# A change to a kernel

A Trainium2 kernel in raw Bass. Each change is traced through the code before it is run; then its result is given, and at the end why.

## The inputs

The reference program's inputs, by name, type and shape:

~~~text
L0_attn_x: float32 [8, 256, 256]
L0_attn_Wq: float32 [256, 2048]
L0_attn_bq: float32 [2048]
L0_attn_Wk: float32 [256, 512]
L0_attn_bk: float32 [512]
L0_attn_Wv: float32 [256, 512]
L0_attn_bv: float32 [512]
L0_attn_Wo: float32 [2048, 256]
L0_attn_bo: float32 [256]
L0_ffn_router_w: float32 [64, 256]
L0_ffn_w1: float32 [64, 96, 256]
L0_ffn_v1: float32 [64, 96, 256]
L0_ffn_w2: float32 [64, 96, 256]
~~~

## The kernel

This version passes the check below. Parts that the changes do not touch are left out, as marked.

~~~python
import concourse.bass as bass
from concourse import mybir
from contextlib import ExitStack, contextmanager
import numpy as np
B, S, D = 8, 256, 256
P = 128
T = B * S
TILES = T // P
KD = D // P
H, DH, KV = 16, 128, 4
G = H // KV
E, TOPK, F, C = 64, 8, 96, 32
EG = 4
GROUPS = E // EG
ROW = D + E
BLOCKS = 4
BT = T // BLOCKS
EPS = 1e-5
SCALE = 1.0 / float(np.sqrt(DH))
LOWEST = -3.0e38
WORK_PER_BLOCK = KV * (G + 1) + KD + KV * 4 + 4
SPLITS = KD + 2 + 2
class Tally:
    def __init__(self, sem):
        self.sem, self.fixed, self.turn = sem, 0, None
    def add(self, n=1):
        self.fixed += n
        return self.now()
    def now(self, back=0):
        value = self.fixed - back
        return value if self.turn is None else self.turn + value
@contextmanager
def turns(engine, count, rates):
    with engine.Fori(0, count) as i:
        before = [t.fixed for t, _ in rates]
        for t, per in rates:
            t.turn = i * per
        yield i
        for (t, per), was in zip(rates, before):
            assert t.fixed - was == per, (t.fixed - was, per)
    for t, per in rates:
        t.fixed += per * (count - 1)
        t.turn = None
def macaron_kernel(nc, x_in, wq_in, bq_in, wk_in, bk_in, wv_in, bv_in, wo_in, bo_in, router_in, up_in, down_in, out):
    f32, f32r, i32, u32 = mybir.dt.float32, mybir.dt.float32r, mybir.dt.int32, mybir.dt.uint32
    ALU, ACT, AX = mybir.AluOpType, mybir.ActivationFunctionType, mybir.AxisListType
    ds = bass.ds
    table = nc.dram_tensor("token_table", (T + 1, ROW), f32).ap()
    ctx = ExitStack()
    with ctx:
        def sem(name):
            return ctx.enter_context(nc.semaphore(name))
        def sb(stack, name, shape, dt=f32):
            return stack.enter_context(nc.sbuf_tensor(name, shape, dt))
        x = sb(ctx, "x", [P, TILES, D])
        ident = sb(ctx, "ident", [P, P])
# ... lines 57 to 62 left out
        bv = sb(ctx, "bv", [P, KV])
# ... lines 64 to 71 left out
        wq = [sb(ctx, f"wq_{n}", [P, KD, H * DH], f32r) for n in ("hi", "lo")]
        wk = [sb(ctx, f"wk_{n}", [P, KD, KV * DH], f32r) for n in ("hi", "lo")]
        wv = [sb(ctx, f"wv_{n}", [P, KD, KV * DH], f32r) for n in ("hi", "lo")]
        wo = [sb(ctx, f"wo_{n}", [P, H, D], f32r) for n in ("hi", "lo")]
# ... lines 76 to 109 left out
        with ExitStack() as attention:
            xn4 = sb(attention, "xn4", [P, 4, D])
            xT = [sb(attention, f"xT_{n}", [P, KD, BT], f32r) for n in ("hi", "lo")]
            q = [sb(attention, f"q_{n}", [P, 2, G, BT], f32r) for n in ("hi", "lo")]
            k = [sb(attention, f"k_{n}", [P, 2, BT], f32r) for n in ("hi", "lo")]
            v = [sb(attention, f"v_{n}", [P, 4, KV * DH], f32r) for n in ("hi", "lo")]
            probs = sb(attention, "probs", [P, 2, 4, S])
            probsT = [sb(attention, f"probsT_{n}", [P, 2, 2, S], f32r) for n in ("hi", "lo")]
            o = [sb(attention, f"o_{n}", [P, G, 2, S], f32r) for n in ("hi", "lo")]
            yT = sb(attention, "yT", [P, KD, BT])
            negmax = sb(attention, "negmax", [P, 2, 4])
            rowsum = sb(attention, "rowsum", [P, 2, 4])
            rowinv = sb(attention, "rowinv", [P, 2, 4])
        bank = [ctx.enter_context(nc.psum_tensor(f"bank{n}", [P, 512], f32)) for n in range(8)]
        scores_ps, probsT_ps, work_ps, out_ps = bank[0:2], bank[2:4], bank[4:6], bank[6:8]
# ... lines 125 to 173 left out
        xn4_ready = sem("xn4_ready")
        work_ready = sem("work_ready")
        work_high = sem("work_high")
        work_taken = sem("work_taken")
        scores_ready = sem("scores_ready")
        negmax_ready = sem("negmax_ready")
        exp_ready = sem("exp_ready")
        probs_ready = sem("probs_ready")
        probsT_raw = sem("probsT_raw")
        probsT_high = sem("probsT_high")
        probsT_taken = sem("probsT_taken")
        y_raw = sem("y_raw")
        yT_ready = sem("yT_ready")
        y_ready = sem("y_ready")
        y_taken = sem("y_taken")
        attention_done = sem("attention_done")
        def fills(n, last):
            kv, r = divmod(n, 4)
            if last and kv == KV - 1:
                return []
            more = [] if last or n != 11 else [("xT", 0), ("xT", 1)]
            return [[("k", 0), ("q", 0)], [("q", 1), ("q", 2)], [("q", 3)], more][r]
        block = ctx.enter_context(nc.Block())
        @block.sync
        def _(sp):
            for n in range(4):
                sp.dma_start(x[:, 4 * n:4 * n + 4, :],
                             x_in[512 * n:512 * n + 512, :].rearrange("(a p) d -> p a d", p=P)).then_inc(x_loaded[n], 16)
            for dst, src in ((router_w, router_in), (bq, bq_in), (bk, bk_in), (bv, bv_in), (bo, bo_in)):
                sp.dma_start(dst[:], src).then_inc(small_loaded, 16)
            xn_seen, weights_seen = Tally(xn_ready), Tally(weights_ready)
            ups_seen, downs_seen = Tally(up_done), Tally(down_done)
            def load_up(g, slot):
                sp.dma_start(up_w[:, slot, :, :, :], up_in[ds(g * P, P), :].rearrange(
                    "p (j k f) -> p j k f", j=EG, k=KD)).then_inc(up_loaded[slot], 16)
            def load_down(g, slot):
                sp.dma_start(down_w[:, slot, :, :], down_in[ds(g * F, F), :].rearrange(
                    "f (j d) -> f j d", j=EG)).then_inc(down_loaded[slot], 16)
            def expert_layer():
                for g in range(4):
                    load_up(g, g)
                for g in range(2):
                    load_down(g, g)
                rows = table[0:T, :].rearrange("(h p b) e -> h p b e", h=2, p=P)
                for n in range(4):
                    sp.wait_ge(xn_ready, xn_seen.add(4))
                    for half in range(2):
                        sp.dma_start(rows[half, :, 2 * n:2 * n + 2, 0:D],
                                     xn[:, 4 * n + half:4 * n + half + 3:2, :]).then_inc(table_written, 16)
                sp.wait_ge(weights_ready, weights_seen.add())
                for half in range(2):
                    sp.dma_start(rows[half, :, :, D:ROW],
                                 expw[:, half:TILES:2, :]).then_inc(table_written, 16)
                with turns(sp, 3, [(ups_seen, 4), (downs_seen, 4)]) as i:
                    for u in range(4):
                        sp.wait_ge(up_done, ups_seen.add())
                        load_up(i * 4 + u + 4, u)
                        sp.wait_ge(down_done, downs_seen.add())
                        load_down(i * 4 + u + 2, u % 2)
                ups_seen.add(4)
                for u in range(2):
                    sp.wait_ge(down_done, downs_seen.add())
                    load_down(14 + u, u)
                downs_seen.add(2)
            expert_layer()
            sp.wait_ge(attention_done, 1)
            expert_layer()
            final_seen = Tally(x_final)
            final_seen.add(TILES)
            with turns(sp, TILES // 2, [(final_seen, 2)]) as i:
                for u in range(2):
                    sp.wait_ge(x_final, final_seen.add())
                    sp.dma_start(out[ds(i * 2 * P + u * P, P), :],
                                 x[:, ds(i * 2 + u, 1), :].rearrange("p a d -> p (a d)")).then_inc(out_stored, 16)
            sp.wait_ge(out_stored, 16 * TILES)
# ... lines 249 to 263 left out
            def expert_layer():
                for half in range(2):
                    nc.gpsimd.iota(key_i32[64 * half:64 * half + 64, :], pattern=[[-1, 4], [-1024, 2], [-8, P]],
                                    base=T - 4 * half, channel_multiplier=0).then_inc(key_raw, 1)
                    pool.wait_ge(key_raw, raw.add())
                nc.gpsimd.tensor_copy(key_of_column[:], key_i32[:]).then_inc(key_ready, 1)
                pool.wait_ge(top8_ready, tops.add())
                nc.gpsimd.tensor_tensor(expw[:], logits[:], top8[:, :, 0:1].to_broadcast([P, TILES, E]),
                                        ALU.subtract).then_inc(shifted, 1)
                pool.wait_ge(chosen_ready, masks.add())
                pool.wait_ge(exps, exp_seen.add())
                nc.gpsimd.tensor_tensor(
                    expw[:].rearrange("p (h i) e -> p h i e", h=2), expw[:].rearrange("p (h i) e -> p h i e", h=2),
                    chosen[:].rearrange("p i h e -> p h i e"), ALU.mult).then_inc(masked, 1)
                pool.wait_ge(winv_ready, inv.add())
                nc.gpsimd.tensor_tensor(expw[:], expw[:], wsum[:, 1, :].unsqueeze(2).to_broadcast([P, TILES, E]),
                                        ALU.mult).then_inc(weights_ready, 1)
                pool.wait_ge(slot_ready, slot_seen.add(2))
                pool.wait_ge(table_written, written.add(160))
                pool.wait_ge(zero_stored, 16)
                for g in range(GROUPS):
                    if g >= 4:
                        pool.wait_ge(gathered[g % 4], arrived[g % 4].now())
                    nc.gpsimd.indirect_dma_start(
                        out=slots[:, g, :], out_offset=None, in_=table[:, :],
                        in_offset=bass.IndirectOffsetOnAxis(ap=slot_index[:, g:g + 1], axis=0),
                    ).then_inc(gathered[g % 4], 16)
                    arrived[g % 4].add(16)
# ... lines 292 to 322 left out
        def _(act):
# ... lines 324 to 329 left out
            def slot_step(s, parity, nxt, cur, prev):
# ... lines 331 to 337 left out
                if cur:
                    act.wait_ge(up_done, up_seen.add())
                    nc.scalar.activation(gate[:, parity, :], bank[2 + parity][:, 0:F], ACT.Silu).then_inc(gate_ready, 1)
                if prev:
                    act.wait_ge(weight_ready, weight_seen.add())
                    act.wait_ge(down_done, down_seen.add())
                    nc.scalar.activation(y_parts[:, ds(s - 1, 1), 0, :].rearrange("p a d -> p (a d)"), bank[7 - parity][:, 0:D],
                                         ACT.Identity, scale=slot_weight[:, ds(s - 1, 1)]).then_inc(y_high, 1)
            def expert_layer():
                deviations()
                with turns(nc.scalar, 4, [(xnT_seen, 2), (logits_seen, 1)]) as i:
                    for pair in range(2):
                        act.wait_ge(xnT_raw, xnT_seen.add())
                        nc.scalar.copy(xnT[:, pair].rearrange("p t k c -> p (t k c)"), bank[pair][:]).then_inc(xnT_ready, 1)
                    act.wait_ge(logits_raw, logits_seen.add())
                    nc.scalar.copy(logits[:, ds(i * 4, 4), :].rearrange("p t e -> p (t e)"),
                                   bank[2][:, 0:4 * E]).then_inc(logits_ready, 1)
                act.wait_ge(shifted, shift_seen.add())
                nc.scalar.activation(expw[:], expw[:], ACT.Exp).then_inc(exps, 1)
                act.wait_ge(slotsT_raw, sT_seen.add())
                nc.scalar.copy(slotsT[:, 0, :, :].rearrange("p k t -> p (k t)"), bank[0][:, 0:KD * P]).then_inc(slotsT_ready, 1)
                slot_step(0, 0, True, True, False)
                with turns(nc.scalar, 3, [(hT_seen, 4), (sT_seen, 4), (up_seen, 4), (weight_seen, 4), (down_seen, 4)]) as i:
                    for u in range(4):
                        slot_step(i * 4 + 1 + u, (1 + u) % 2, True, True, True)
                for s in range(13, GROUPS + 1):
                    slot_step(s, s % 2, s < GROUPS - 1, s < GROUPS, True)
# ... lines 365 to 367 left out
            uses = [0]
            def take_high(dst, bias=None):
                act.wait_ge(work_ready, work_seen.add())
                src = work_ps[uses[0] % 2]
                uses[0] += 1
                src = src[:] if dst.ndim == 2 else src[:].rearrange("p (h s) -> p h s", h=2)
                if bias is None:
                    nc.scalar.copy(dst, src).then_inc(work_high, 1)
                else:
                    nc.scalar.activation(dst, src, ACT.Identity, bias=bias).then_inc(work_high, 1)
            def take_fill(what, n, kv):
                if what == "k":
                    take_high(k[0][:, kv % 2, :], bk[:, kv:kv + 1])
                elif what == "q":
                    take_high(q[0][:, kv % 2, n, :], bq[:, G * kv + n:G * kv + n + 1])
                else:
                    take_high(xT[0][:, n, :])
            def exps_of(n, head):
                act.wait_ge(scores_ready, scores_seen.add())
                act.wait_ge(negmax_ready, max_seen.add())
                for qt in range(2):
                    t = 2 * head + qt
                    nc.scalar.activation(probs[:, n % 2, t, :], scores_ps[head][:, qt * S:qt * S + S], ACT.Exp,
                                         bias=negmax[:, n % 2, t:t + 1],
                                         accum_out=rowsum[:, n % 2, t:t + 1]).then_inc(exp_ready, 1)
            def steps(last):
                for n in range(16):
                    kv, r = divmod(n, 4)
                    bb, hp = divmod(r, 2)
                    for head in range(2):
                        act.wait_ge(probsT_raw, pT_seen.add())
                        nc.scalar.copy(probsT[0][:, head].rearrange("p c s -> p (c s)"),
                                       probsT_ps[head][:]).then_inc(probsT_high, 1)
                    more = list(fills(n, last))
                    for head in range(2):
                        if not (last and n == 15):
                            exps_of(n + 1, head)
                        if more:
                            take_fill(*more.pop(0), (kv + 1) % KV)
                    take_high(o[0][:, 2 * hp:2 * hp + 2, bb, :], bv[:, kv:kv + 1])
                if not last:
                    for t in range(4):
                        take_high(v[0][:, t, :])
                act.wait_ge(y_raw, y_seen.add())
                for d in range(KD):
                    nc.scalar.activation(yT[:, d, :], out_ps[d][:], ACT.Identity, bias=bo[:, d:d + 1]).then_inc(yT_ready, 1)
            act.wait_ge(small_loaded, 80)
            act.wait_ge(bq_scaled, 1)
            deviations()
            for n in range(KD):
                take_fill("xT", n, 0)
            for t in range(4):
                take_high(v[0][:, t, :])
            for what, n in [("k", 0)] + [("q", g) for g in range(G)]:
                take_fill(what, n, 0)
            for head in range(2):
                exps_of(0, head)
            with turns(nc.scalar, BLOCKS - 1, [(work_seen, WORK_PER_BLOCK), (pT_seen, 32), (scores_seen, 32),
                                               (max_seen, 32), (y_seen, 1)]):
                steps(False)
            steps(True)
            expert_layer()
        @block.vector
        def _(dve):
            linked = Tally(link)
            def tie(ins):
                ins.then_inc(link, 1)
                dve.wait_ge(link, linked.add())
            nc.vector.sem_inc(down_free, 2)
            tie(nc.vector.memset(quadrant[:], 0.0))
# ... lines 438 to 445 left out
            def layer_norm_stats(first):
                for a in range(TILES):
                    if first and a % 4 == 0:
                        dve.wait_ge(x_loaded[a // 4], 16)
                    last = nc.vector.bn_stats(stats[:, a, :], x[:, a, :])
                tie(last)
# ... lines 452 to 458 left out
                tie(nc.vector.scalar_tensor_tensor(var, var, 1.0 / D, gap2, ALU.mult, ALU.add))
                nc.vector.tensor_scalar(var, var, EPS, None, ALU.add).then_inc(var_ready, 1)
                dve.wait_ge(root_ready, roots_seen.add())
                tie(nc.vector.reciprocal(rstd, gap2))
                tie(nc.vector.tensor_tensor(gap2, rstd, rstd, ALU.mult))
# ... lines 464 to 466 left out
            def slot_step(s, parity, u, cur, prev):
                if cur:
                    dve.wait_ge(gathered[u], arrived[u].add(16))
                    tie(nc.vector.tensor_tensor(weight4[:, parity, :], slots[:, ds(s, 1), ds(s + D, EG, step=GROUPS)].rearrange(
                        "p a e -> p (a e)"), quadrant[:], ALU.mult))
                    nc.vector.tensor_reduce(slot_weight[:, ds(s, 1)], weight4[:, parity, :], AX.X, ALU.add).then_inc(weight_ready, 1)
                    dve.wait_ge(gate_ready, gates_seen.add())
                    nc.vector.tensor_tensor(hidden[:, parity, :], gate[:, parity, :], bank[2 + parity][:, F:2 * F],
                                            ALU.mult).then_inc(hidden_ready, 1)
# ... lines 476 to 482 left out
            def expert_layer(first):
# ... lines 484 to 536 left out
                def add(a, u):
                    dve.wait_ge(combined, combined_seen.add())
                    xa = x[:, ds(a, 1), :].rearrange("p a d -> p (a d)")
                    tie(nc.vector.tensor_tensor(xa, xa, bank[u][:, 0:D], ALU.add))
                    nc.vector.tensor_tensor(xa, xa, bank[u][:, D:2 * D], ALU.add).then_inc(x_final, 1)
                mark(0)
                with turns(nc.vector, TILES // 2 - 1, [(linked, 3), (combined_seen, 2)]) as i:
# ... lines 544 to 550 left out
                add(TILES - 1, 1)
                dve.wait_ge(x_final, TILES if first else 2 * TILES)
            def first_keys(n):
                return slot_keys[:, 8 * n:8 * n + 8]
            expert_layer(True)
            dve.wait_ge(small_loaded, 80)
            nc.vector.tensor_scalar(bq[:], bq[:], SCALE, None, ALU.mult).then_inc(bq_scaled, 1)
            dve.wait_ge(bq_scaled, 1)
            high_work, pT_high = Tally(work_high), Tally(probsT_high)
            scores_seen, exp_seen, y_seen = Tally(scores_ready), Tally(exp_ready), Tally(y_ready)
            uses = [0]
            def normalise_tokens(i):
                for t in range(4):
                    a = i * 4 + t if isinstance(i, int) else i * 4 + (t + 4)
                    last = nc.vector.tensor_scalar(xn4[:, t, :], x[:, ds(a, 1), :].rearrange("p a d -> p (a d)"),
                                                   mean[:, ds(a, 1)], rstd[:, ds(a, 1)], ALU.subtract, ALU.mult)
                last.then_inc(xn4_ready, 1)
            def take_low(hi, lo, bias=None):
                dve.wait_ge(work_high, high_work.add())
                src = work_ps[uses[0] % 2]
                uses[0] += 1
                src = src[:] if hi.ndim == 2 else src[:].rearrange("p (h s) -> p h s", h=2)
                if bias is None:
                    nc.vector.tensor_tensor(lo, src, hi.bitcast(f32), ALU.subtract).then_inc(work_taken, 1)
                else:
                    nc.vector.scalar_tensor_tensor(lo, src, bias, hi.bitcast(f32), ALU.add, ALU.subtract).then_inc(work_taken, 1)
            def take_fill(what, n, kv):
                if what == "k":
                    take_low(*[t[:, kv % 2, :] for t in k], bk[:, kv:kv + 1])
                elif what == "q":
                    take_low(*[t[:, kv % 2, n, :] for t in q], bq[:, G * kv + n:G * kv + n + 1])
                else:
                    take_low(*[t[:, n, :] for t in xT])
            def maxima(n):
                for head in range(2):
                    dve.wait_ge(scores_ready, scores_seen.add())
                    nc.vector.reduce_max(negmax[:, n % 2, 2 * head:2 * head + 2],
                                         scores_ps[head][:].rearrange("p (t s) -> p t s", t=2), AX.X,
                                         negate=True).then_inc(negmax_ready, 1)
            def normalise_probs(n):
                dve.wait_ge(exp_ready, exp_seen.add(4))
                tie(nc.vector.reciprocal(rowinv[:, n % 2, :], rowsum[:, n % 2, :]))
                for t in range(4):
                    last = nc.vector.tensor_scalar(probs[:, n % 2, t, :], probs[:, n % 2, t, :],
                                                   rowinv[:, n % 2, t:t + 1], None, ALU.mult)
                last.then_inc(probs_ready, 1)
            def steps(i, last):
                for n in range(16):
                    kv, r = divmod(n, 4)
                    bb, hp = divmod(r, 2)
                    for head in range(2):
                        dve.wait_ge(probsT_high, pT_high.add())
                        nc.vector.tensor_tensor(probsT[1][:, head].rearrange("p c s -> p (c s)"), probsT_ps[head][:],
                                                probsT[0][:, head].rearrange("p c s -> p (c s)").bitcast(f32),
                                                ALU.subtract).then_inc(probsT_taken, 1)
                    if not (last and n == 15):
                        maxima(n + 1)
                    for what, m in fills(n, last):
                        take_fill(what, m, (kv + 1) % KV)
                    if n == 9 and not last:
                        normalise_tokens(i)
                    if not (last and n == 15):
                        normalise_probs(n + 1)
                    take_low(*[t[:, 2 * hp:2 * hp + 2, bb, :] for t in o], bv[:, kv:kv + 1])
                if not last:
                    for t in range(4):
                        take_low(*[w[:, t, :] for w in v])
                for pair in range(2):
                    dve.wait_ge(y_ready, y_seen.add())
                    xa = x[:, ds(i * 4 + 2 * pair, 2), :].rearrange("p t d -> p (t d)")
                    last_add = nc.vector.tensor_tensor(xa, xa, probsT_ps[pair][:], ALU.add)
                    last_add.then_inc(y_taken, 1)
            layer_norm_stats(False)
            dve.wait_ge(weights_split, SPLITS)
            normalise_tokens(0)
            for n in range(KD):
                take_fill("xT", n, 0)
            for t in range(4):
                take_low(*[w[:, t, :] for w in v])
            for what, n in [("k", 0)] + [("q", g) for g in range(G)]:
                take_fill(what, n, 0)
            maxima(0)
            normalise_probs(0)
            with turns(nc.vector, BLOCKS - 1, [(linked, 16), (high_work, WORK_PER_BLOCK), (pT_high, 32),
                                               (scores_seen, 32), (exp_seen, 64), (y_seen, 2)]) as i:
                steps(i, False)
            steps(BLOCKS - 1, True)
            dve.wait_ge(y_taken, 2 * BLOCKS)
            nc.vector.sem_inc(attention_done, 1)
            expert_layer(False)
        @block.tensor
        def _(pe):
# ... lines 643 to 655 left out
            def slot_step(s, parity, nxt, cur, prev):
                if prev:
                    pe.wait_ge(hidden_ready, hidden_seen.add())
                    nc.tensor.transpose(bank[5 - parity][0:F, 0:P], hidden[:, 1 - parity, :], ident[:]).then_inc(hiddenT_raw, 1)
                if nxt:
                    transpose_slots(s + 1, 1 - parity, (s + 1) % 4)
# ... lines 662 to 677 left out
            def expert_layer(first):
                for n in range(4):
# ... lines 680 to 687 left out
                    for pair in range(2):
                        pe.wait_ge(xnT_ready, xnT_seen.add())
                        if pair == 0 and logits_taken.now() > 0:
                            pe.wait_ge(logits_ready, logits_taken.now())
                        for t in range(2):
                            for kd in range(KD):
# ... lines 694 to 709 left out
                for s in range(GROUPS + 1):
                    slot_step(s, s % 2, s < GROUPS - 1, s < GROUPS, s > 0)
                pe.wait_ge(down_free, free_seen.now() + 2)
                with turns(nc.tensor, TILES // 2, [(hot_seen, 2)]) as i:
                    for u in range(2):
# ... lines 715 to 719 left out
            pe.wait_ge(constants, 2)
            pe.wait_ge(small_loaded, 80)
            expert_layer(True)
            taken, xn4_seen, pT_taken = Tally(work_taken), Tally(xn4_ready), Tally(probsT_taken)
            probs_seen, yT_seen, y_out = Tally(probs_ready), Tally(yT_ready), Tally(y_taken)
            uses = [0]
            issued = Tally(work_taken)
            def work():
                if not (issued.turn is None and issued.fixed < 2):
                    pe.wait_ge(work_taken, issued.now(back=1))
                issued.add()
                uses[0] += 1
                return work_ps[(uses[0] - 1) % 2]
            def three(dst, w, m, start, stop):
                mm(dst, w[0], m[0], start=start, stop=False)
                mm(dst, w[0], m[1], start=False, stop=False)
                return mm(dst, w[1], m[0], start=False, stop=stop)
            def project(what, n, kv):
                ps = work()
                if what == "xT":
                    for t in range(4):
                        last = nc.tensor.transpose(ps[:, t * P:t * P + P], xn4[:, t, n * P:n * P + P], ident[:])
                else:
                    w, c = (wk, kv * DH) if what == "k" else (wq, (G * kv + n) * DH)
                    for kd in range(KD):
                        last = three(ps[:], [a[:, kd, c:c + DH] for a in w], [a[:, kd, :] for a in xT], kd == 0, kd == KD - 1)
                last.then_inc(work_ready, 1)
            def project_v():
                for t in range(4):
                    ps = work()
                    for kd in range(KD):
                        last = three(ps[:], [a[:, kd, t * P:t * P + P] for a in xT], [a[:, kd, :] for a in wv], kd == 0, kd == KD - 1)
                    last.then_inc(work_ready, 1)
            def scores(n):
                kv, r = divmod(n % 16, 4)
                bb, hp = divmod(r, 2)
                for head in range(2):
                    for qt in range(2):
                        c = bb * S + qt * P
                        last = three(scores_ps[head][:, qt * S:qt * S + S], [a[:, kv % 2, 2 * hp + head, c:c + P] for a in q],
                                     [a[:, kv % 2, bb * S:bb * S + S] for a in k], True, True)
                    last.then_inc(scores_ready, 1)
            def steps(i, last_block):
                for n in range(16):
                    kv, r = divmod(n, 4)
                    bb, hp = divmod(r, 2)
                    if n == 0:
                        pe.wait_ge(y_taken, y_out.now())
                    pe.wait_ge(probs_ready, probs_seen.add())
                    for head in range(2):
                        for qt in range(2):
                            for c in range(2):
                                last = nc.tensor.transpose(probsT_ps[head][:, c * S + qt * P:c * S + qt * P + P],
                                                           probs[:, n % 2, 2 * head + qt, c * P:c * P + P], ident[:])
                        last.then_inc(probsT_raw, 1)
                    if not (last_block and n == 15):
                        if r == 3:
                            pe.wait_ge(work_taken, issued.now(back=1))
                        scores(n + 1)
                    if n == 11 and not last_block:
                        pe.wait_ge(xn4_ready, xn4_seen.add())
                    for what, m in fills(n, last_block):
                        if n == 12 and what == "k":
                            pe.wait_ge(work_taken, issued.now(back=1))
                        project(what, m, (kv + 1) % KV)
                    if r == 0 and kv > 0:
                        project_out(kv - 1, len(fills(n, last_block)))
                    pe.wait_ge(probsT_taken, pT_taken.add(2))
                    if n == 0:
                        pe.wait_ge(work_taken, issued.now(back=2))
                    ps = work()
                    for c in range(2):
                        last = three(ps[:].rearrange("p (h s) -> p h s", h=2), [a[:, 2 * bb + c, kv * DH:kv * DH + DH] for a in v],
                                     [a[:, :, c, :] for a in probsT], c == 0, c == 1)
                    last.then_inc(work_ready, 1)
                if not last_block:
                    project_v()
                project_out(KV - 1, 0 if last_block else 4)
                yT_seen.add(KD)
                pe.wait_ge(yT_ready, yT_seen.now())
                for pair in range(2):
                    for t in range(2):
                        for d in range(KD):
                            c = (2 * pair + t) * P
                            last = nc.tensor.transpose(probsT_ps[pair][:, t * D + d * P:t * D + d * P + P],
                                                       yT[:, d, c:c + P], ident[:])
                    last.then_inc(y_ready, 1)
                y_out.add(2)
            def project_out(kv, since):
                pe.wait_ge(work_taken, issued.now(back=since))
                for d in range(KD):
                    for g in range(G):
                        last = three(out_ps[d][:], [a[:, G * kv + g, d * P:d * P + P] for a in wo],
                                     [a[:, g, :, :].rearrange("p b s -> p (b s)") for a in o],
                                     kv == 0 and g == 0, kv == KV - 1 and g == G - 1)
                if kv == KV - 1:
                    last.then_inc(y_raw, 1)
            pe.wait_ge(weights_split, SPLITS)
            pe.wait_ge(xn4_ready, xn4_seen.add())
            for n in range(KD):
                project("xT", n, 0)
            pe.wait_ge(work_taken, issued.now())
            project_v()
            for what, n in [("k", 0)] + [("q", g) for g in range(G)]:
                project(what, n, 0)
            pe.wait_ge(work_taken, issued.now())
            scores(0)
            with turns(nc.tensor, BLOCKS - 1, [(issued, WORK_PER_BLOCK), (xn4_seen, 1), (pT_taken, 32), (probs_seen, 16),
                                               (yT_seen, KD), (y_out, 2)]) as i:
                steps(i, False)
            steps(BLOCKS - 1, True)
            expert_layer(False)
def kernel(L0_attn_x, L0_attn_Wq, L0_attn_bq, L0_attn_Wk, L0_attn_bk, L0_attn_Wv, L0_attn_bv, L0_attn_Wo, L0_attn_bo,
           L0_ffn_router_w, L0_ffn_w1, L0_ffn_v1, L0_ffn_w2):
# ... lines 834 to 850 left out
    args = [nc.dram_tensor(n, a.shape, mybir.dt.from_np(a.dtype), kind="ExternalInput").ap() for n, a in arrays.items()]
    result = nc.dram_tensor("out", (T, D), mybir.dt.float32, kind="ExternalOutput").ap()
# ... lines 853 to 856 left out
~~~

## The check

Each version is built for the chip and then run in the instruction-level simulator with its race detector on. The run must end, and the outputs must be finite and agree with the reference within bounds. A version can fail by a data race, a semaphore race, a deadlock, NaN or inf, wrong values, a read of memory that it has not written, or a refusal by the build. The simulator fills memory that was never written with NaN and refuses most reads of bytes that still belong to an earlier tile.

## Change 1, to the kernel above

~~~diff
--- before.py
+++ after.py
@@ -18,7 +18,8 @@
 EPS = 1e-5
 SCALE = 1.0 / float(np.sqrt(DH))
 LOWEST = -3.0e38
-WORK_PER_BLOCK = KV * (G + 1) + KD + KV * 4 + 4
+STEPS = 16
+WORK_PER_BLOCK = KV * (G + 1) + KD + STEPS + 4 + 2
 SPLITS = KD + 2 + 2
 class Tally:
     def __init__(self, sem):
@@ -115,7 +116,7 @@
             v = [sb(attention, f"v_{n}", [P, 4, KV * DH], f32r) for n in ("hi", "lo")]
             probs = sb(attention, "probs", [P, 2, 4, S])
             probsT = [sb(attention, f"probsT_{n}", [P, 2, 2, S], f32r) for n in ("hi", "lo")]
-            o = [sb(attention, f"o_{n}", [P, G, 2, S], f32r) for n in ("hi", "lo")]
+            o = [sb(attention, f"o_{n}", [P, 2, 2, S], f32r) for n in ("hi", "lo")]
             yT = sb(attention, "yT", [P, KD, BT])
             negmax = sb(attention, "negmax", [P, 2, 4])
             rowsum = sb(attention, "rowsum", [P, 2, 4])
@@ -185,14 +186,23 @@
         y_raw = sem("y_raw")
         yT_ready = sem("yT_ready")
         y_ready = sem("y_ready")
-        y_taken = sem("y_taken")
         attention_done = sem("attention_done")
+        def place(n):
+            return n // 4 % KV, n % 4 // 2, n % 2
+        first_fills = ([("xT", h, 0) for h in range(KD)] + [("v", t, 0) for t in range(2)] + [("k", 0, 0)]
+                       + [("q", g, 0) for g in range(G)])
         def fills(n, last):
-            kv, r = divmod(n, 4)
-            if last and kv == KV - 1:
+            if last and n >= 12:
                 return []
-            more = [] if last or n != 11 else [("xT", 0), ("xT", 1)]
-            return [[("k", 0), ("q", 0)], [("q", 1), ("q", 2)], [("q", 3)], more][r]
+            kv = (n // 4 + 1) % KV
+            r = n % 4
+            more = [("k", 0, kv), ("q", 0, kv)] if r == 0 else [("q", r, kv)]
+            if n == 11 and not last:
+                more += [("xT", h, 0) for h in range(KD)]
+            tile = {14: 0, 15: 1, 0: 2, 16: 2, 1: 3}.get(n)
+            if tile is not None:
+                more.append(("v", tile, 0))
+            return more
         block = ctx.enter_context(nc.Block())
         @block.sync
         def _(sp):
@@ -381,7 +391,7 @@
                 elif what == "q":
                     take_high(q[0][:, kv % 2, n, :], bq[:, G * kv + n:G * kv + n + 1])
                 else:
-                    take_high(xT[0][:, n, :])
+                    take_high((xT if what == "xT" else v)[0][:, n, :])
             def exps_of(n, head):
                 act.wait_ge(scores_ready, scores_seen.add())
                 act.wait_ge(negmax_ready, max_seen.add())
@@ -390,42 +400,41 @@
                     nc.scalar.activation(probs[:, n % 2, t, :], scores_ps[head][:, qt * S:qt * S + S], ACT.Exp,
                                          bias=negmax[:, n % 2, t:t + 1],
                                          accum_out=rowsum[:, n % 2, t:t + 1]).then_inc(exp_ready, 1)
-            def steps(last):
-                for n in range(16):
-                    kv, r = divmod(n, 4)
-                    bb, hp = divmod(r, 2)
-                    for head in range(2):
-                        act.wait_ge(probsT_raw, pT_seen.add())
-                        nc.scalar.copy(probsT[0][:, head].rearrange("p c s -> p (c s)"),
-                                       probsT_ps[head][:]).then_inc(probsT_high, 1)
-                    more = list(fills(n, last))
-                    for head in range(2):
-                        if not (last and n == 15):
-                            exps_of(n + 1, head)
-                        if more:
-                            take_fill(*more.pop(0), (kv + 1) % KV)
-                    take_high(o[0][:, 2 * hp:2 * hp + 2, bb, :], bv[:, kv:kv + 1])
-                if not last:
-                    for t in range(4):
-                        take_high(v[0][:, t, :])
+            def output():
                 act.wait_ge(y_raw, y_seen.add())
                 for d in range(KD):
                     nc.scalar.activation(yT[:, d, :], out_ps[d][:], ACT.Identity, bias=bo[:, d:d + 1]).then_inc(yT_ready, 1)
+            def step(n, last=False):
+                kv, bb, hp = place(n)
+                if not (last and n == 15):
+                    for head in range(2):
+                        exps_of(n + 1, head)
+                for head in range(2):
+                    act.wait_ge(probsT_raw, pT_seen.add())
+                    nc.scalar.copy(probsT[0][:, head].rearrange("p c s -> p (c s)"),
+                                   probsT_ps[head][:]).then_inc(probsT_high, 1)
+                if n == STEPS:
+                    output()
+                for job in fills(n, last):
+                    take_fill(*job)
+                take_high(o[0][:, n % 2, :, :], bv[:, kv:kv + 1])
+                if n == STEPS:
+                    uses[0] += 2
             act.wait_ge(small_loaded, 80)
             act.wait_ge(bq_scaled, 1)
             deviations()
-            for n in range(KD):
-                take_fill("xT", n, 0)
-            for t in range(4):
-                take_high(v[0][:, t, :])
-            for what, n in [("k", 0)] + [("q", g) for g in range(G)]:
-                take_fill(what, n, 0)
+            for job in first_fills:
+                take_fill(*job)
             for head in range(2):
                 exps_of(0, head)
-            with turns(nc.scalar, BLOCKS - 1, [(work_seen, WORK_PER_BLOCK), (pT_seen, 32), (scores_seen, 32),
+            step(0)
+            with turns(nc.scalar, BLOCKS - 1, [(work_seen, WORK_PER_BLOCK - 2), (pT_seen, 32), (scores_seen, 32),
                                                (max_seen, 32), (y_seen, 1)]):
-                steps(False)
-            steps(True)
+                for n in range(1, STEPS + 1):
+                    step(n)
+            for n in range(1, STEPS):
+                step(n, last=True)
+            output()
             expert_layer()
         @block.vector
         def _(dve):
@@ -580,7 +589,7 @@
                 elif what == "q":
                     take_low(*[t[:, kv % 2, n, :] for t in q], bq[:, G * kv + n:G * kv + n + 1])
                 else:
-                    take_low(*[t[:, n, :] for t in xT])
+                    take_low(*[t[:, n, :] for t in (xT if what == "xT" else v)])
             def maxima(n):
                 for head in range(2):
                     dve.wait_ge(scores_ready, scores_seen.add())
@@ -594,48 +603,46 @@
                     last = nc.vector.tensor_scalar(probs[:, n % 2, t, :], probs[:, n % 2, t, :],
                                                    rowinv[:, n % 2, t:t + 1], None, ALU.mult)
                 last.then_inc(probs_ready, 1)
-            def steps(i, last):
-                for n in range(16):
-                    kv, r = divmod(n, 4)
-                    bb, hp = divmod(r, 2)
-                    for head in range(2):
-                        dve.wait_ge(probsT_high, pT_high.add())
-                        nc.vector.tensor_tensor(probsT[1][:, head].rearrange("p c s -> p (c s)"), probsT_ps[head][:],
-                                                probsT[0][:, head].rearrange("p c s -> p (c s)").bitcast(f32),
-                                                ALU.subtract).then_inc(probsT_taken, 1)
-                    if not (last and n == 15):
-                        maxima(n + 1)
-                    for what, m in fills(n, last):
-                        take_fill(what, m, (kv + 1) % KV)
-                    if n == 9 and not last:
-                        normalise_tokens(i)
-                    if not (last and n == 15):
-                        normalise_probs(n + 1)
-                    take_low(*[t[:, 2 * hp:2 * hp + 2, bb, :] for t in o], bv[:, kv:kv + 1])
-                if not last:
-                    for t in range(4):
-                        take_low(*[w[:, t, :] for w in v])
+            def output(i):
                 for pair in range(2):
                     dve.wait_ge(y_ready, y_seen.add())
                     xa = x[:, ds(i * 4 + 2 * pair, 2), :].rearrange("p t d -> p (t d)")
-                    last_add = nc.vector.tensor_tensor(xa, xa, probsT_ps[pair][:], ALU.add)
-                    last_add.then_inc(y_taken, 1)
+                    nc.vector.tensor_tensor(xa, xa, work_ps[uses[0] % 2][:], ALU.add).then_inc(work_taken, 1)
+                    uses[0] += 1
+            def step(n, i=None, last=False):
+                kv, bb, hp = place(n)
+                if not (last and n == 15):
+                    maxima(n + 1)
+                for head in range(2):
+                    dve.wait_ge(probsT_high, pT_high.add())
+                    nc.vector.tensor_tensor(probsT[1][:, head].rearrange("p c s -> p (c s)"), probsT_ps[head][:],
+                                            probsT[0][:, head].rearrange("p c s -> p (c s)").bitcast(f32),
+                                            ALU.subtract).then_inc(probsT_taken, 1)
+                if not (last and n == 15):
+                    normalise_probs(n + 1)
+                for job in fills(n, last):
+                    take_fill(*job)
+                if n == 9 and not last:
+                    normalise_tokens(i)
+                take_low(*[t[:, n % 2, :, :] for t in o], bv[:, kv:kv + 1])
+                if n == STEPS:
+                    output(i)
             layer_norm_stats(False)
             dve.wait_ge(weights_split, SPLITS)
             normalise_tokens(0)
-            for n in range(KD):
-                take_fill("xT", n, 0)
-            for t in range(4):
-                take_low(*[w[:, t, :] for w in v])
-            for what, n in [("k", 0)] + [("q", g) for g in range(G)]:
-                take_fill(what, n, 0)
+            for job in first_fills:
+                take_fill(*job)
             maxima(0)
             normalise_probs(0)
-            with turns(nc.vector, BLOCKS - 1, [(linked, 16), (high_work, WORK_PER_BLOCK), (pT_high, 32),
+            step(0)
+            with turns(nc.vector, BLOCKS - 1, [(linked, 16), (high_work, WORK_PER_BLOCK - 2), (pT_high, 32),
                                                (scores_seen, 32), (exp_seen, 64), (y_seen, 2)]) as i:
-                steps(i, False)
-            steps(BLOCKS - 1, True)
-            dve.wait_ge(y_taken, 2 * BLOCKS)
+                for n in range(1, STEPS + 1):
+                    step(n, i)
+            for n in range(1, STEPS):
+                step(n, last=True)
+            output(BLOCKS - 1)
+            dve.wait_ge(work_taken, len(first_fills) + BLOCKS * WORK_PER_BLOCK - (1 + G) - KD - 2)
             nc.vector.sem_inc(attention_done, 1)
             expert_layer(False)
         @block.tensor
@@ -720,114 +727,123 @@
             pe.wait_ge(constants, 2)
             pe.wait_ge(small_loaded, 80)
             expert_layer(True)
-            taken, xn4_seen, pT_taken = Tally(work_taken), Tally(xn4_ready), Tally(probsT_taken)
-            probs_seen, yT_seen, y_out = Tally(probs_ready), Tally(yT_ready), Tally(y_taken)
-            uses = [0]
+            xn4_seen, pT_taken, probs_seen, yT_seen = Tally(xn4_ready), Tally(probsT_taken), Tally(probs_ready), Tally(yT_ready)
+            exp_seen, scored, uses = Tally(exp_ready), [False], [0]
             issued = Tally(work_taken)
+            last_use = {}
             def work():
                 if not (issued.turn is None and issued.fixed < 2):
                     pe.wait_ge(work_taken, issued.now(back=1))
                 issued.add()
                 uses[0] += 1
                 return work_ps[(uses[0] - 1) % 2]
-            def three(dst, w, m, start, stop):
-                mm(dst, w[0], m[0], start=start, stop=False)
-                mm(dst, w[0], m[1], start=False, stop=False)
-                return mm(dst, w[1], m[0], start=False, stop=stop)
+            def three(dst, w, m, start, stop, shared=False):
+                mm(dst, w[0], m[0], start=start, stop=False, skip_group_check=shared)
+                mm(dst, w[0], m[1], start=False, stop=False, skip_group_check=shared)
+                return mm(dst, w[1], m[0], start=False, stop=stop, skip_group_check=shared)
+            def on_chip(what):
+                pe.wait_ge(work_taken, issued.now(back=uses[0] - last_use[what]))
             def project(what, n, kv):
                 ps = work()
                 if what == "xT":
                     for t in range(4):
                         last = nc.tensor.transpose(ps[:, t * P:t * P + P], xn4[:, t, n * P:n * P + P], ident[:])
+                elif what == "v":
+                    for kd in range(KD):
+                        last = three(ps[:], [a[:, kd, n * P:n * P + P] for a in xT], [a[:, kd, :] for a in wv], kd == 0, kd == KD - 1)
                 else:
                     w, c = (wk, kv * DH) if what == "k" else (wq, (G * kv + n) * DH)
                     for kd in range(KD):
                         last = three(ps[:], [a[:, kd, c:c + DH] for a in w], [a[:, kd, :] for a in xT], kd == 0, kd == KD - 1)
                 last.then_inc(work_ready, 1)
-            def project_v():
-                for t in range(4):
-                    ps = work()
-                    for kd in range(KD):
-                        last = three(ps[:], [a[:, kd, t * P:t * P + P] for a in xT], [a[:, kd, :] for a in wv], kd == 0, kd == KD - 1)
-                    last.then_inc(work_ready, 1)
+                last_use[(what, n) if what in "qv" else what] = uses[0]
             def scores(n):
-                kv, r = divmod(n % 16, 4)
-                bb, hp = divmod(r, 2)
+                kv, bb, hp = place(n)
+                if n % 4 == 0:
+                    on_chip("k")
+                if n % 4 < 2:
+                    on_chip(("q", 2 * hp + 1))
                 for head in range(2):
+                    if scored[0]:
+                        pe.wait_ge(exp_ready, exp_seen.add(2))
                     for qt in range(2):
                         c = bb * S + qt * P
                         last = three(scores_ps[head][:, qt * S:qt * S + S], [a[:, kv % 2, 2 * hp + head, c:c + P] for a in q],
                                      [a[:, kv % 2, bb * S:bb * S + S] for a in k], True, True)
                     last.then_inc(scores_ready, 1)
-            def steps(i, last_block):
-                for n in range(16):
-                    kv, r = divmod(n, 4)
-                    bb, hp = divmod(r, 2)
-                    if n == 0:
-                        pe.wait_ge(y_taken, y_out.now())
-                    pe.wait_ge(probs_ready, probs_seen.add())
+                scored[0] = True
+            def transpose_probs(n):
+                pe.wait_ge(probs_ready, probs_seen.add())
+                for head in range(2):
+                    for qt in range(2):
+                        for c in range(2):
+                            last = nc.tensor.transpose(probsT_ps[head][:, c * S + qt * P:c * S + qt * P + P],
+                                                       probs[:, n % 2, 2 * head + qt, c * P:c * P + P], ident[:])
+                    last.then_inc(probsT_raw, 1)
+            def output_product(n):
+                kv, bb, hp = place(n)
+                on_chip("o")
+                for d in range(KD):
                     for head in range(2):
-                        for qt in range(2):
-                            for c in range(2):
-                                last = nc.tensor.transpose(probsT_ps[head][:, c * S + qt * P:c * S + qt * P + P],
-                                                           probs[:, n % 2, 2 * head + qt, c * P:c * P + P], ident[:])
-                        last.then_inc(probsT_raw, 1)
-                    if not (last_block and n == 15):
-                        if r == 3:
-                            pe.wait_ge(work_taken, issued.now(back=1))
-                        scores(n + 1)
-                    if n == 11 and not last_block:
-                        pe.wait_ge(xn4_ready, xn4_seen.add())
-                    for what, m in fills(n, last_block):
-                        if n == 12 and what == "k":
-                            pe.wait_ge(work_taken, issued.now(back=1))
-                        project(what, m, (kv + 1) % KV)
-                    if r == 0 and kv > 0:
-                        project_out(kv - 1, len(fills(n, last_block)))
-                    pe.wait_ge(probsT_taken, pT_taken.add(2))
-                    if n == 0:
-                        pe.wait_ge(work_taken, issued.now(back=2))
+                        last = three(out_ps[d][:, bb * S:bb * S + S], [a[:, G * kv + 2 * hp + head, d * P:d * P + P] for a in wo],
+                                     [a[:, n % 2, head, :] for a in o], n % STEPS == 0 and head == 0, n % STEPS == STEPS - 1 and head == 1,
+                                     shared=True)
+                if n % STEPS == STEPS - 1:
+                    last.then_inc(y_raw, 1)
+            def output():
+                pe.wait_ge(yT_ready, yT_seen.add(KD))
+                for pair in range(2):
                     ps = work()
-                    for c in range(2):
-                        last = three(ps[:].rearrange("p (h s) -> p h s", h=2), [a[:, 2 * bb + c, kv * DH:kv * DH + DH] for a in v],
-                                     [a[:, :, c, :] for a in probsT], c == 0, c == 1)
-                    last.then_inc(work_ready, 1)
-                if not last_block:
-                    project_v()
-                project_out(KV - 1, 0 if last_block else 4)
-                yT_seen.add(KD)
-                pe.wait_ge(yT_ready, yT_seen.now())
-                for pair in range(2):
                     for t in range(2):
                         for d in range(KD):
                             c = (2 * pair + t) * P
-                            last = nc.tensor.transpose(probsT_ps[pair][:, t * D + d * P:t * D + d * P + P],
-                                                       yT[:, d, c:c + P], ident[:])
+                            last = nc.tensor.transpose(ps[:, t * D + d * P:t * D + d * P + P], yT[:, d, c:c + P], ident[:])
                     last.then_inc(y_ready, 1)
-                y_out.add(2)
-            def project_out(kv, since):
-                pe.wait_ge(work_taken, issued.now(back=since))
-                for d in range(KD):
-                    for g in range(G):
-                        last = three(out_ps[d][:], [a[:, G * kv + g, d * P:d * P + P] for a in wo],
-                                     [a[:, g, :, :].rearrange("p b s -> p (b s)") for a in o],
-                                     kv == 0 and g == 0, kv == KV - 1 and g == G - 1)
-                if kv == KV - 1:
-                    last.then_inc(y_raw, 1)
+            def step(n, last=False):
+                kv, bb, hp = place(n)
+                if not (last and n == 15):
+                    scores(n + 1)
+                transpose_probs(n)
+                if n == STEPS:
+                    output_product(n - 1)
+                jobs = fills(n, last)
+                for m, job in enumerate(jobs):
+                    if n == 11 and job[0] == "xT" and job[1] == 0:
+                        pe.wait_ge(xn4_ready, xn4_seen.add())
+                    if n == 12 and m == 0:
+                        on_chip("xT")
+                    project(*job)
+                    if m == 0 and 0 < n < STEPS:
+                        output_product(n - 1)
+                if not jobs:
+                    output_product(n - 1)
+                pe.wait_ge(probsT_taken, pT_taken.add(2))
+                if n % STEPS in (0, 2):
+                    on_chip(("v", 2 * bb + 1))
+                ps = work()
+                for c in range(2):
+                    product = three(ps[:].rearrange("p (h s) -> p h s", h=2), [a[:, 2 * bb + c, kv * DH:kv * DH + DH] for a in v],
+                                    [a[:, :, c, :] for a in probsT], c == 0, c == 1)
+                product.then_inc(work_ready, 1)
+                last_use["o"] = uses[0]
+                if n == STEPS:
+                    output()
             pe.wait_ge(weights_split, SPLITS)
             pe.wait_ge(xn4_ready, xn4_seen.add())
-            for n in range(KD):
-                project("xT", n, 0)
-            pe.wait_ge(work_taken, issued.now())
-            project_v()
-            for what, n in [("k", 0)] + [("q", g) for g in range(G)]:
-                project(what, n, 0)
-            pe.wait_ge(work_taken, issued.now())
+            for n, job in enumerate(first_fills):
+                if n == KD:
+                    on_chip("xT")
+                project(*job)
             scores(0)
+            step(0)
             with turns(nc.tensor, BLOCKS - 1, [(issued, WORK_PER_BLOCK), (xn4_seen, 1), (pT_taken, 32), (probs_seen, 16),
-                                               (yT_seen, KD), (y_out, 2)]) as i:
-                steps(i, False)
-            steps(BLOCKS - 1, True)
+                                               (exp_seen, 64), (yT_seen, KD)]):
+                for n in range(1, STEPS + 1):
+                    step(n)
+            for n in range(1, STEPS):
+                step(n, last=True)
+            output_product(STEPS - 1)
+            output()
             expert_layer(False)
 def kernel(L0_attn_x, L0_attn_Wq, L0_attn_bq, L0_attn_Wk, L0_attn_bk, L0_attn_Wv, L0_attn_bv, L0_attn_Wo, L0_attn_bo,
            L0_ffn_router_w, L0_ffn_w1, L0_ffn_v1, L0_ffn_w2):
~~~

### Trace

1. The diff in order.
 - Constants: `STEPS = 16`; `WORK_PER_BLOCK` becomes 20+2+16+4+2 = 44.
 - `o` shrinks to `[P, 2, 2, S]`, indexed by `n % 2`.
 - Semaphore `y_taken` goes; `place` is new; `first_fills` and a new `fills` carry the v tiles.
 - ACT: `exps_of` now precedes the probsT copies; `output()` is split off; the loop runs n = 1..16.
 - DVE: same rotation; y is read from `work_ps` (banks 4, 5) and increments `work_taken`.
 - PE: `on_chip`, `last_use`, new `exp_ready` waits, one output product per step in half banks of `out_ps` (6, 7), y transposes into `work_ps`.

2. Turn counts. Fills for n = 1..16: k 4, q 16, xT 2, v 4 (n = 14, 15, 16, 1), making 26. With 16 value products that is 42, and PE `output()` calls `work()` twice: 44. ACT and DVE count 42 = `WORK_PER_BLOCK - 2`, because y uses `y_ready`. The others: `pT` 32, `scores_seen` 32, `max_seen` 32, `exp_seen` 16·4 = 64 on both PE and DVE, `probs_seen` 16, `xn4_seen` 1, `yT_seen` 2, ACT `y_seen` 1, DVE `y_seen` 2, `linked` 16. Every assertion holds.

3. Total. Before the loop: 9 first fills plus step 0 (k, q0, v2, product), 13. Three turns add 132. Tail: fills for n = 1..11 are 2+1+1+2+1+1+1+2+1+1+1 = 14, then 15 products and 2 y jobs, 31. Sum 176. The DVE waits for 9+176-5-2-2 = 176. Equal.

4. Work bank parity. ACT adds 2 to `uses` at n = 16 for the y pair; DVE increments it in `output`; PE in `work()`. All enter the loop at 13 and advance by 44, even, so the traced bank holds in every trip. `work()` waits for all but the newest use, so the bank from two uses back is free.

5. Does `last_use` mislead later trips? At n = 1, trip 0, `on_chip("o")` follows one project: uses 14, last 13, back 1, threshold 13. In trip 1 the threshold is 57, and the two y jobs lie between product 16 and this point, so product 16 is number 55. The wait is two stricter. DVE takes those y jobs after `y_ready` alone, so nothing circular arises. References inside a turn are exact, and the tail is traced after n = 16.

6. Were the removed waits needed? `y_taken` guarded `probsT_ps` against y; y no longer goes there. `work_taken` at r == 3 is replaced by `on_chip("k")` and `on_chip(("q", ...))`. scores(4) in step 3 needs k, q0, q1 from steps 0 and 1; scores(5) in step 4 needs q2, q3 from steps 2 and 3; scores(16) uses k from n = 12 and q1 from 13; scores(17) waits for q3 from 15. scores(0) waits for k and q1, and scores(1) for q3. Covered.

7. Scores banks 0, 1 and the probs pair. scores(n+1) is now issued before transpose_probs(n), but `pe.wait_ge(exp_ready, exp_seen.add(2))` makes head 0 wait for 2, then head 1 for 4, at n+1 = 1. Each exp waited for `negmax_ready`, so DVE's read is over too. exps_of(n+1) overwrites the probs slot that transpose_probs(n-1) read; PE issued that before scores(n+1), and the Trainium skill states that matmuls complete in program order, so `scores_ready` covers it. negmax slot n-1: DVE passed `exp_ready` for n-1 in normalise_probs before maxima(n+1). rowsum slot n-1 was read before `probs_ready`, which PE awaited earlier.

8. probsT. PE awaits `probsT_taken` before each value product, so both readers have left banks 2 and 3 before the next transposes. ACT rewrites `probsT[0]` after `probsT_raw`, which follows the previous product in PE order. No gap.

9. Is the smaller `o` overwritten early? Slot n%2 was last read by output_product(n-2), issued in step n-1. ACT writes o(n) only after the `work_ready` of product n, later on PE. For n = 16 the slot is that of 14, read in step 15. In step 16 output_product(15) comes before the fills, waiting for o(15). Shapes: `[P,2,S]` against `p h s`, agreeing.

10. v and xT. v0 and v1 are rewritten at 14 and 15; their last readers are products 12 and 13 (bb 0). v2 at 16 follows product 15; v3 comes at 17 = step 1. Product 16 waits for v1, product 18 (n = 2) for v3. xT is rewritten at n = 11 after q3, with v3 long issued; n = 12 waits `on_chip("xT")` before k. The k buffer filled at n = 4 (kv 2, slot 0) was last read by scores(3) in step 2; at 16 slot 1 was last read by scores(15) in step 14.

11. Shared output bank. Only n%16 == 0, head 0 passes start, once per bank d. The skill says this clears bits over the whole bank and quadrants while other columns overwrite on first touch. n = 0, 1 fill columns 0..255; n = 2 meets clear bits in columns 256..511 and overwrites; n = 4 accumulates on 0..255. A per-half start would have wiped the first half, but none is issued. The stop flag lands only on the bb 1 half; the skill calls `last_mm` equal to 0x0, and `skip_group_check` is passed for these. The body of `mm` is left out, so its acceptance of that keyword cannot be confirmed.

12. Output reuse. ACT reads banks 6, 7 after `y_raw`; PE awaits two `yT_ready` before the y transposes, and output_product(16) follows in the next trip's step 1. yT's next overwrite waits for the next `y_raw`, after those transposes. Every tile of x is added once: block i at n = 16 of trip i, block 3 in the tail.

13. Cycle at n = 16? PE: scores 17, transposes 16, output product 15, fills, product, then y. ACT: exps 17, copies, output on `y_raw`, fills, o. DVE: maxima, lows, probs 17, fills, o, y. Each wait names something earlier on its partner. At n = 9 DVE makes xn4, awaited at n = 11; the fourth block makes none and waits for none.

14. Space falls by 8 KiB per partition (two `o` tensors). Tensors after `o` shift lower, and which expert buffers they overlay is left out. DVE starts attention after the first layer's `x_final`, and SP reloads after `attention_done`.

15. Weighing. No fault appears in the printed lines. The riskiest new access is the half-bank accumulation in `out_ps`, closed by `n % STEPS == 0 and head == 0`; next is the stale distance in `last_use`, which errs towards waiting longer. The unseen `mm` signature and buffer overlay leave some doubt. The forecast is a pass.

Verdict before the run: it passes the check (chance of passing: 86 in 100).

### Result

The version passed the check.

## Why change 1 passed

A near version failed with a data race:

~~~text
RaceCondition: Single-core race (core 0)
WRITE(v_hi) without proper synchronization with prior op READ(v_hi) which is PE instruction #1240, but this WRITE is only synchronized with PE instructions through #1238.
Prior Instruction I-4924 :  PE Matmult out=[dt.float32@bank5_set:[[512, 128], [1, 512]]] in=[dt.float32r@probsT_lo_set:[[1024, 128], [512, 2], [1, 256]], dt.float32r@v_hi_set+384:[[2048, 128], [1, 128]]] start_tensor_calc=False stop_tensor_calc=False tile_size=(128, 128) tile_position=(0, 0) 
[cut]
~~~

From that version to this one:

~~~diff
--- before.py
+++ after.py
@@ -190,5 +190,5 @@
         def place(n):
             return n // 4 % KV, n % 4 // 2, n % 2
-        first_fills = ([("xT", h, 0) for h in range(KD)] + [("v", t, 0) for t in range(4)] + [("k", 0, 0)]
+        first_fills = ([("xT", h, 0) for h in range(KD)] + [("v", t, 0) for t in range(2)] + [("k", 0, 0)]
                        + [("q", g, 0) for g in range(G)])
         def fills(n, last):
@@ -200,6 +200,7 @@
             if n == 11 and not last:
                 more += [("xT", h, 0) for h in range(KD)]
-            if 12 <= n < 16:
-                more += [("v", r, 0)]
+            tile = {14: 0, 15: 1, 0: 2, 16: 2, 1: 3}.get(n)
+            if tile is not None:
+                more.append(("v", tile, 0))
             return more
         block = ctx.enter_context(nc.Block())
@@ -642,5 +643,5 @@
                 step(n, last=True)
             output(BLOCKS - 1)
-            dve.wait_ge(work_taken, len(first_fills) + 3 + BLOCKS * WORK_PER_BLOCK - 3 - 4 - KD - G - 1)
+            dve.wait_ge(work_taken, len(first_fills) + BLOCKS * WORK_PER_BLOCK - (1 + G) - KD - 2)
             nc.vector.sem_inc(attention_done, 1)
             expert_layer(False)
@@ -756,5 +757,5 @@
                         last = three(ps[:], [a[:, kd, c:c + DH] for a in w], [a[:, kd, :] for a in xT], kd == 0, kd == KD - 1)
                 last.then_inc(work_ready, 1)
-                last_use[(what, n) if what == "q" else what] = uses[0]
+                last_use[(what, n) if what in "qv" else what] = uses[0]
             def scores(n):
                 kv, bb, hp = place(n)
@@ -818,6 +819,6 @@
                     output_product(n - 1)
                 pe.wait_ge(probsT_taken, pT_taken.add(2))
-                if n % STEPS == 0:
-                    on_chip("v")
+                if n % STEPS in (0, 2):
+                    on_chip(("v", 2 * bb + 1))
                 ps = work()
                 for c in range(2):
~~~

The place that could most easily have broken is the rewriting of `v` inside the step loop, for the next block, while the current one still reads it. Products 12 and 13 (bb 0) read tiles 0 and 1; products 14 and 15 read tiles 2 and 3. The map `{14: 0, 15: 1, 0: 2, 16: 2, 1: 3}` puts each projection on PE behind the last reader of its tile. ACT and DVE write only behind `work_ready` and `work_high`, so they inherit that order.

The near version used `if 12 <= n < 16: more += [("v", r, 0)]`. At n = 12 it projected tile 0 before product 12, so the `work_ready` that released ACT's write did not cover that product. The message fits: the read is `v_hi_set+384`, tile 0 at the columns of kv 3, with `probsT_lo` moving, which is the second matmul of `three`. The write is ordered only through #1238, the read is #1240. That makes #1238 likely the projection's last matmul and n = 12 the likely step; the message does not name the step.

With the later map, tiles 2 and 3 come in steps 0 and 1, hence `range(2)` in `first_fills`, the per-tile `last_use`, and `on_chip(("v", 2 * bb + 1))` at 0 and 2. The rule comes from the code and the message; the Trainium skill adds that engines synchronise only through semaphores and matmuls complete in program order.

On a chip. No chip run of this version is shown, and a pass in the simulator leaves that open.

The trace in hindsight. The forecast was right. Step 10 decided it: it set each `v` rewrite against its last reader (12 and 13 for tiles 0 and 1, product 15 before v2, v3 in step 17) and each first reader against its `on_chip`. The counts recompute: 26 fills, 42, 44, and 176 at the last wait; thresholds 13 and 57, with product 16 as number 55.

Steps 11 and 14 rested partly on left-out lines, the body of `mm` and the overlay of expert buffers; the pass settles both for the build and the simulator. Step 15 ranked the half-bank accumulation as riskiest, while the near version broke on `v`, which step 10 had closed.

To carry over. When projections that refill a buffer are moved into the loop that still reads it, check for each tile that the refilling matmul is issued after the tile's last reader on PE, since the evacuating engine's wait on that matmul covers nothing issued later; then check that the first new reader waits for that tile.
